# A change to a kernel

A Trainium2 kernel in raw Bass for eight cores. Each change is traced through the code before it is run; then its result is given, and at the end why.

## The inputs

From the reference program:

~~~python
kernel_name = 'mk_seq_postln_d4_jaxref_r8_7d17a3'
~~~

The reference program's inputs, by name, type and shape, before any split over the cores:

~~~text
L0_attn_x: float32 [16, 256, 128]
L0_attn_Wq: float32 [128, 128]
L0_attn_bq: float32 [128]
L0_attn_Wdown: float32 [128, 32]
L0_attn_bdown: float32 [32]
L0_attn_Wup: float32 [32, 256]
L0_attn_bup: float32 [256]
L0_attn_Wout: float32 [128, 128]
L0_attn_bout: float32 [128]
L0_ffn_wg1: float32 [128, 32]
L0_ffn_bg1: float32 [32]
L0_ffn_wg2: float32 [32, 8]
L0_ffn_w_in: float32 [8, 128, 256]
L0_ffn_w_out: float32 [8, 256, 128]
L1_attn_w_down_q: float32 [64, 128]
L1_attn_w_down_kv: float32 [64, 128]
L1_attn_w_up_q: float32 [1024, 64]
L1_attn_w_up_k: float32 [1024, 64]
L1_attn_w_up_v: float32 [1024, 64]
L1_attn_w_out: float32 [128, 1024]
L1_attn_ln_scale: float32 [128]
L1_attn_ln_bias: float32 [128]
L1_ffn_g_shared: float32 [128]
L1_ffn_W1_s: float32 [2, 128, 512]
L1_ffn_b1_s: float32 [2, 512]
L1_ffn_W2_s: float32 [2, 512, 128]
L1_ffn_b2_s: float32 [2, 128]
L1_ffn_g_routed: float32 [128]
L1_ffn_W1_r: float32 [8, 128, 512]
L1_ffn_b1_r: float32 [8, 512]
L1_ffn_W2_r: float32 [8, 512, 128]
L1_ffn_b2_r: float32 [8, 128]
L1_ffn_centroids: float32 [128, 8]
L2_attn_in_proj_w: float32 [512, 128]
L2_attn_conv_w: float32 [256, 4]
L2_attn_conv_b: float32 [256]
L2_attn_x_proj_w: float32 [40, 256]
L2_attn_dt_proj_w: float32 [256, 8]
L2_attn_dt_proj_b: float32 [256]
L2_attn_A_log: float32 [256, 16]
L2_attn_D: float32 [256]
L2_attn_out_proj_w: float32 [128, 256]
L2_ffn_shared_w1: float32 [512, 128]
L2_ffn_shared_w2: float32 [128, 512]
L2_ffn_experts_w1: float32 [8, 512, 128]
L2_ffn_experts_w2: float32 [8, 128, 512]
L2_ffn_gate_w: float32 [8, 128]
L3_attn_Wq: float32 [128, 128]
L3_attn_bq: float32 [128]
L3_attn_Wk: float32 [128, 128]
L3_attn_bk: float32 [128]
L3_attn_Wv: float32 [128, 128]
L3_attn_bv: float32 [128]
L3_attn_Wo: float32 [128, 128]
L3_attn_bo: float32 [128]
L3_ffn_w_gate: float32 [352, 128]
L3_ffn_w_up: float32 [352, 128]
L3_ffn_w_down: float32 [128, 352]
~~~

## The kernel

This version passes the check below. Parts that the changes do not touch are left out, as marked.

~~~python
from collections import namedtuple
from contextlib import ExitStack
import concourse.bass as bass
from concourse import mybir
F32, F32R, BF16 = mybir.dt.float32, mybir.dt.float32r, mybir.dt.bfloat16
ALU = mybir.AluOpType
ACT = mybir.ActivationFunctionType
AX = mybir.AxisListType
P = 128
NCORES = 8
SEQS, T, D = 16, 256, 128
S = SEQS // NCORES
NTOK = S * T
KC = T // P
NTILE = NTOK // P
# ... lines 16 to 19 left out
class Room(ExitStack):
# ... lines 21 to 23 left out
    def __call__(self, name, shape, dt=F32):
        return self.enter_context(self.nc.sbuf_tensor(f"{self.tag}_{name}", shape, dt, side=self.side))
class Chain:
    def __init__(self, eng, sem):
        self.eng, self.sem, self.k = eng, sem, 0
# ... lines 29 to 32 left out
def mm3(nc, out, wh, wl, xh, xl, start=True, stop=True):
    nc.tensor.matmul(out, wh, xh, start=start, stop=False)
    nc.tensor.matmul(out, wl, xh, start=False, stop=False)
    return nc.tensor.matmul(out, wh, xl, start=False, stop=stop)
class Tail:
# ... lines 38 to 41 left out
        def sem(name):
            return prog.semaphore(f"{room.tag}_{name}{s}")
# ... lines 44 to 60 left out
    def dve_low(self, dve):
        dve.wait_ge(self.xh_kept, 1)
        self.nc.vector.tensor_tensor(self.prog.XL[:, self.cols], self.turn_ps, self.prog.XH[:, self.cols].bitcast(F32),
# ... lines 64 to 67 left out
    def act(self, act):
        act.wait_ge(self.xt_ps, 1)
        act.activation(self.prog.XH[:, self.cols], self.turn_ps, ACT.Copy).then_inc(self.xh_kept, 1)
    def pe(self, pe):
        pe.wait_ge(self.x_done, 1)
        for t in range(KC):
            m = self.nc.tensor.transpose(self.turn_ps[:, t * P:(t + 1) * P], self.x[:, t, :], self.prog.idF[:])
        m.then_inc(self.xt_ps, 1)
class Program:
# ... lines 77 to 79 left out
    def build(self):
        nc = self.nc
        with ExitStack() as c:
            self.X = c.enter_context(nc.sbuf_tensor("X", [P, NTILE, D], F32))
            self.XH = c.enter_context(nc.sbuf_tensor("XH", [P, NTOK], F32R))
            self.XL = c.enter_context(nc.sbuf_tensor("XL", [P, NTOK], F32R))
            self.idF = c.enter_context(nc.sbuf_tensor("idF", [P, P], F32))
# ... lines 87 to 96 left out
            f0_setup, f0 = self.mixture(f0_room, "mlp", ACT.Gelu, 0, 2, turned=False)
# ... lines 98 to 102 left out
            f1_setup, f1 = self.mixture(f1_room, "sigmoid", ACT.Gelu, 2, 4, rms=True, biases=True)
# ... lines 104 to 110 left out
            f2_setup, f2 = self.mixture(f2_room, "logits", ACT.Silu, 1, 4, high_by="vector")
# ... lines 112 to 163 left out
    def load_x(self, first):
        nc, I = self.nc, self.ins
# ... lines 166 to 168 left out
        def sync(sp):
            sp.dma_start(xt_in, I["xt"]).then_inc(xt_loaded, 16)
            first.sync(sp)
            sp.dma_start(self.idF[:], I["ident"]).then_inc(self.x_loaded, 16)
# ... lines 173 to 177 left out
        def scalar(act):
            act.wait_ge(xt_loaded, 16)
            act.activation(self.XH[:], xt_in, ACT.Copy).then_inc(x_high, 1)
            first.scalar(act)
        def vector(dve):
            dve.wait_ge(x_high, 1)
            dve.tensor_tensor(self.XL[:], xt_in, self.XH[:].bitcast(F32), ALU.subtract).then_inc(self.x_low, 1)
            first.vector(dve)
        return Engines(sync, gpsimd, scalar, first.tensor, vector)
    def head_attention(self, sb):
        nc, I, ps = self.nc, self.ins, self.ps
        H, DH, DL = 16, 8, 32
        SCALE = 1.0 / float(DH) ** 0.5
        def sem(name):
            return self.semaphore("a0_" + name)
# ... lines 193 to 209 left out
        def setup_scalar(act):
            act.wait_ge(w_loaded, 32)
            act.activation(wh[:], w_in[:], ACT.Copy)
            act.activation(uh[:], up_in[:], ACT.Copy).then_inc(split, 1)
# ... lines 214 to 218 left out
        def main(load):
# ... lines 220 to 268 left out
            def scalar(act, ahead):
                load.scalar(act)
                act.wait_ge(loaded, LOADED)
                for s in range(S):
                    act.wait_ge(lat_ps[s], 1)
                    act.activation(lat_h[s][:], bB[s][0:DL, 0:T], ACT.Identity, bias=vec[0:DL, 2:3]).then_inc(lat_half[s], 1)
                for s in range(S):
                    act.wait_ge(v_ps[s], 1)
                    act.activation(qkv[s][:, 2, :], bB[s][:, T:2 * T], ACT.Identity, bias=vec[:, 5:6]).then_inc(v_done[s], 1)
                for s in range(S):
                    for t in range(KC):
                        act.wait_ge(tok_ps[s], t + 1)
                        act.activation(tok[s][:, t, 0:2, :, :].rearrange("p k h d -> p (k h d)"),
                                       (bA, bC)[t][s][:, 0:2 * D], ACT.Copy).then_inc(tok_kept[s], 1)
                for s in range(S):
                    for t in range(KC):
                        act.wait_ge(vtok_ps[s], t + 1)
                        act.activation(tok[s][:, t, 2, :, :].rearrange("p h d -> p (h d)"),
                                       (bA, bC)[t][s][:, 2 * D:3 * D], ACT.Copy).then_inc(vtok_kept[s], 1)
                ahead(act)
                for s in range(S):
                    for t in range(KC):
                        act.wait_ge(shifted[s], t + 1)
                        act.activation(pe_[s][:, t, :, :], s_[s][:, t, :, :], ACT.Exp, scale=SCALE).then_inc(exp_done[s], 1)
                for s in range(S):
                    act.wait_ge(ont_ps[s], 1)
                    act.activation(ot[s][:], bB[s][:, 0:T], ACT.Copy).then_inc(ont_kept[s], 1)
                for s in range(S):
                    tail[s].act(act)
            def tensor(pe, ahead):
# ... lines 299 to 302 left out
                for s in range(S):
                    xh, xl = self.XH[:, s * T:(s + 1) * T], self.XL[:, s * T:(s + 1) * T]
                    mm3(nc, bB[s][0:DL, 0:T], wh[:, 2 * D:NW], wl[:, 2 * D:NW], xh, xl).then_inc(lat_ps[s], 1)
                for s in range(S):
                    xh, xl = self.XH[:, s * T:(s + 1) * T], self.XL[:, s * T:(s + 1) * T]
                    mm3(nc, bA[s][:, 0:T], wh[:, 0:D], wl[:, 0:D], xh, xl)
                    mm3(nc, bA[s][:, T:2 * T], wh[:, D:2 * D], wl[:, D:2 * D], xh, xl).then_inc(q_ps[s], 1)
                for s in range(S):
                    pe.wait_ge(lat_split[s], 1)
                    for r, o_ in enumerate((bC[s][:, 0:T], bC[s][:, T:2 * T], bB[s][:, T:2 * T])):
                        m = mm3(nc, o_, uh[:, r * D:(r + 1) * D], ul[:, r * D:(r + 1) * D], lat_h[s][:], lat_l[s][:])
# ... lines 314 to 317 left out
                for s in range(S):
                    pe.wait_ge(qk_done[s], 2)
                    for t in range(KC):
                        for k in range(2):
                            m = nc.tensor.transpose((bA, bC)[t][s][:, k * D:(k + 1) * D], qkv[s][:, k, t * P:(t + 1) * P],
                                                    self.idF[:])
                        m.then_inc(tok_ps[s], 1)
                for s in range(S):
                    pe.wait_ge(v_done[s], 1)
                    for t in range(KC):
                        pe.wait_ge(tok_kept[s], t + 1)
                        nc.tensor.transpose((bA, bC)[t][s][:, 2 * D:3 * D], qkv[s][:, 2, t * P:(t + 1) * P],
                                            self.idF[:]).then_inc(vtok_ps[s], 1)
                for s in range(S):
                    pe.wait_ge(on_done[s], KC)
                    for t in range(KC):
                        m = nc.tensor.transpose(bB[s][:, t * P:(t + 1) * P],
                                                on[s][:, t, :, :].rearrange("p h d -> p (h d)"), self.idF[:])
# ... lines 336 to 384 left out
                        link(v.tensor_reduce(o[s][:, t, :, :],
                                             prod[s][:, t, :].rearrange("p (h d g) -> p h d g", h=H, d=DH), AX.X, ALU.add))
                        v.tensor_tensor(on[s][:, t, :, :], o[s][:, t, :, :],
                                        rec[s][:, t, :].unsqueeze(2).broadcast_to([P, H, DH]), ALU.mult).then_inc(on_done[s], 1)
                for s in range(S):
                    tail[s].dve_stats(dve, link)
                for s in range(S):
                    tail[s].dve_norm(dve)
                for s in range(S):
                    tail[s].dve_low(dve)
            return Engines(sync, gpsimd, scalar, tensor, vector)
        return setup, main
    def mixture(self, sb, router, act_fn, n_shared, ht, rms=False, biases=False, turned=True,
                high_by="scalar"):
        nc, I, ps, tag = self.nc, self.ins, self.ps, sb.tag
        NR = 8
        NE = n_shared + NR
# ... lines 402 to 416 stand in the diff
        rank = sb("rank", [P, NR])
        sel = sb("sel", [2 * GK, NR * P], F32R)
        G = sb("G", [P, NTILE, 2, GK])
        w_in = sb("w_in", [P, RAW, 2 * H])
        w_h, w_l = sb("w_h", [P, WR, 2 * H], F32R), sb("w_l", [P, WR, 2 * H], F32R)
        loads = [(wr_in, "wr"), (rank, "rank")]
        if router == "mlp":
            wg2, bg1 = sb("wg2", [32, NR]), sb("bg1", [32, 1])
            loads += [(wg2, "wg2"), (bg1, "bg1")]
        if biases:
            b1, b2 = sb("b1", [P, NE * ht]), sb("b2", [NE, P])
            loads += [(b1, "b1"), (b2, "b2")]
        if rms:
            gains = sb("gains", [P, 2])
            loads += [(gains, "gains")]
        first_loaded = [sem(f"first_expert_loaded{k}") for k in range(RAW)]
        wr_loaded, sel_loaded, wr_high, first_high, g_set = (sem("router_loaded"), sem("selectors_loaded"), sem("router_high"),
# ... lines 434 to 440 left out
        def setup_scalar(act):
            for e in range(EARLY):
                act.wait_ge(first_loaded[e], 16)
                act.activation(w_h[:, e, :], w_in[:, e, :], ACT.Copy).then_inc(first_high, 1)
            act.wait_ge(wr_loaded, 16 * len(loads))
            act.activation(wrh[:], wr_in[:], ACT.Copy).then_inc(wr_high, 1)
        def setup_vector(dve):
# ... lines 448 to 450 left out
            dve.wait_ge(wr_loaded, 16 * len(loads))
            nc.vector.tensor_copy(wrh[:], wr_in[:]).then_inc(wr_high, 1)
        def setup_gpsimd(pool):
            pool.dma_start(sel[:], I[f"{tag}_sel"]).then_inc(sel_loaded, 16)
            for e in range(EARLY):
                pool.wait_ge(first_high, e + 1)
                pool.tensor_tensor(w_l[:, e, :], w_in[:, e, :], w_h[:, e, :].bitcast(F32), ALU.subtract)
            pool.memset(G[:], 0.0).then_inc(g_set, 1)
            if n_shared:
                pool.wait_ge(g_set, 1)
                pool.memset(G[:, :, 0, 0:n_shared], 1.0)
            pool.wait_ge(wr_high, 1)
            pool.tensor_tensor(wrl[:], wr_in[:], wrh[:].bitcast(F32), ALU.subtract)
            pool.wait_ge(sel_loaded, 16)
        setup = Engines(setup_sync, setup_gpsimd, *((idle, idle, setup_vector) if high_by == "vector" else
                                                    (setup_scalar, idle, idle)))
        def main():
# ... lines 468 to 474 stand in the diff
                hid_r = sb("hid_r", [32, NB])
            if biases:
                gt = sb("gt", [NE, NB])
            if rms:
                st, mv, ve, rs, xn = (sb("st", [P, NTILE, 6]), sb("mv", [P, NTILE, 2]), sb("ve", [P, NTILE]),
                                      sb("rs", [P, NTILE]), sb("xn", [P, NTILE, D]))
                RH, RL = sb("RH", [P, 2, NB], F32R), sb("RL", [P, 2, NB], F32R)
            tail = [Tail(self, sb, s, ps[bH[s]][:, 0:T], ps[bH[s]][:, T:2 * T], gain=2.0 if rms else 1.0) for s in range(S)]
            hid_ps, hid_kept, v_ps = sem("router_hidden"), sem("router_hidden_kept"), sem("logits_ready")
            shifted, exp_done, g_done, once = sem("logits_shifted"), sem("scores_ready"), sem("gates_ready"), sem("dve_chain")
            gt_ps, gt_high, gt_low, bias_ps = sem("gatesT_ready"), sem("gates_high"), sem("gates_low"), sem("gated_biases")
# ... lines 486 to 492 stand in the diff
                sse, rrs, rn_done, rnt_ps, rh_done, rl_done = (sem("mean_squares"), sem("rms_rstd"), sem("rms_ready"),
                                                               sem("rmsT_ready"), sem("rms_high"), sem("rms_low"))
            def acc_count(r):
                return r + 1 if n_shared == 0 else r + 2
            def gate_at(r):
# ... lines 498 to 503 stand in the diff
                if rms:
                    g = 0 if e < n_shared else 1
                    return RH[:, g, :], RL[:, g, :]
                return self.XH[:], self.XL[:]
            def sync(sp, ahead):
                ahead(sp, slice(1, None))
                for e in range(RAW, NE):
                    if e - RAW >= EARLY:
                        sp.wait_ge(w_low, e - RAW - EARLY + 1)
                    sp.dma_start(w_in[:, e % RAW, :], I[f"{tag}_w"][e * P:(e + 1) * P, :]).then_inc(w_loaded[e % RAW], 16)
                ahead(sp, slice(1))
            def gpsimd(pool, ahead):
                def low(e):
                    pool.wait_ge(w_high, e - EARLY + 1)
                    pool.tensor_tensor(w_l[:, e % WR, :], w_in[:, e % RAW, :], w_h[:, e % WR, :].bitcast(F32),
                                       ALU.subtract).then_inc(w_low, 1)
                if rms:
                    pool.wait_ge(sse, 1)
                    pool.tensor_tensor(rs[:], ve[:], self.mhalf[:, 0:NTILE], ALU.pow).then_inc(rrs, 1)
                for e in range(NE):
# ... lines 524 to 526 left out
                    if acc_count(r) > 1 and 0 <= r < NR - 1:
                        pool.wait_ge(o_read, r + 1)
                        pool.wait_ge(acc_done, acc_count(r) - 1)
                        pool.tensor_tensor(acc[:], acc[:], tmp[:, r % 2, :], ALU.add).then_inc(acc_done, 1)
                    for k in range(e * ht, (e + 1) * ht):
                        ahead(pool, pieces(k))
                    if e == NE - EARLY - 1:
                        ahead(pool, slice(1))
                for s in range(S):
                    tail[s].pool(pool)
            def scalar(act, ahead):
                def split(e):
                    if e >= RAW:
                        act.wait_ge(w_loaded[e % RAW], 16 * (e // RAW))
                    if e >= WR:
                        act.wait_ge(o_ps, (e - WR + 1) * ht)
                    act.activation(w_h[:, e % WR, :], w_in[:, e % RAW, :], ACT.Copy).then_inc(w_high, 1)
                if router == "mlp":
                    act.wait_ge(hid_ps, 1)
                    act.activation(hid_r[:], ps[bR][0:32, :], ACT.Gelu, bias=bg1[:, 0:1]).then_inc(hid_kept, 1)
                act.wait_ge(shifted, 1)
                act.activation(te[:], ta[:], ACT.Sigmoid if router == "sigmoid" else ACT.Exp).then_inc(exp_done, 1)
# ... lines 549 to 562 stand in the diff
                        m = act.activation(gst_hi[GK:2 * GK, :], ps[bR][GK:2 * GK, :], ACT.Copy)
                        if biases:
                            m = act.activation(gt[:], ps[bR][0:NE, :], ACT.Copy)
                        m.then_inc(gt_high, 1)
                    for r in range(NR):
                        if gate_at(r) == k:
# ... lines 569 to 575 stand in the diff
                    if n_shared and k == n_shared * ht + LAG - 1:
                        if biases:
                            act.wait_ge(bias_ps, 1)
                        else:
                            act.wait_ge(o_ps, n_shared * ht)
                        act.activation(acc[:], ps[bO[0]][:], ACT.Copy).then_inc(acc_done, 1)
                ahead(act, slice(1))
                for s in range(S if turned else 0):
                    tail[s].act(act)
            def tensor(pe, ahead):
                if router == "mlp":
# ... lines 587 to 603 stand in the diff
                    if j == 0:
                        if e >= EARLY:
                            pe.wait_ge(w_low, e - EARLY + 1)
# ... lines 607 to 613 stand in the diff
                def gates_turned():
                    pe.wait_ge(g_done, 1)
                    for t in range(NTILE):
                        m = nc.tensor.transpose(ps[bR][0:2 * GK, t * P:(t + 1) * P], G[:, t, :, :].rearrange("p u k -> p (u k)"),
                                                self.idF[:])
                    m.then_inc(gt_ps, 1)
# ... lines 620 to 630 stand in the diff
                    pe.wait_ge(h_split, k + 1)
                    first, final = j == 0, j == ht - 1
                    if r < 0:
                        bank, first = bO[0], k == 0
                        final = k == n_shared * ht - 1 and not biases
                    else:
                        bank = bO[(r + (n_shared > 0)) % 2]
                        if first and r == 1 and n_shared:
                            pe.wait_ge(acc_done, 1)
                        elif first and r >= 2:
                            pe.wait_ge(o_read, r - 1)
                    s = slice(H + j * P, H + (j + 1) * P)
                    mm3(nc, ps[bank][:], w_h[:, e % WR, s], w_l[:, e % WR, s], hh[:, k % HR, :], hl[:, k % HR, :],
                        start=first, stop=final).then_inc(o_ps, 1)
                    if biases and k == n_shared * ht - 1:
                        pe.wait_ge(gt_high, 1)
                        nc.tensor.matmul(ps[bank][:], b2[:], gt[:], start=False, stop=True).then_inc(bias_ps, 1)
                for k in range(NU + LAG):
                    if k < NU:
                        hidden(k)
                    if k == GT:
                        gates_turned()
                    for r in range(NR):
                        if gate_at(r) == k:
                            gate(r)
                    if k >= LAG:
                        outward(k - LAG)
                    if k == NU - 1:
                        ahead(pe, slice(1))
                pe.wait_ge(acc_done, acc_count(NR - 2))
                for s in range(S):
                    pe.wait_ge(last_gated, s + 1)
                    for t in range(KC):
                        cols = slice(s * T + t * P, s * T + (t + 1) * P)
                        out = tail[s].out_ps[:, t * P:(t + 1) * P]
                        nc.tensor.matmul(out, acc[:, cols], self.idF[:], start=True, stop=False)
                        m = nc.tensor.matmul(out, tmp[:, (NR - 1) % 2, cols], self.idF[:], start=False, stop=True)
                    m.then_inc(tail[s].y_ps, 1)
                for s in range(S if turned else 0):
                    tail[s].pe(pe)
            def vector(dve, ahead):
                v = nc.vector
                link = Chain(dve, once)
                def wide(m):
                    return m[:].unsqueeze(2).broadcast_to([P, NTILE, NR])
                def choose(vals, out):
                    link(v.tensor_reduce(m1[:], vals[:], AX.X, ALU.max))
                    link(v.tensor_tensor(tb_[:], vals[:], wide(m1), ALU.is_equal))
                    link(v.tensor_tensor(tb_[:], tb_[:], rank[:].unsqueeze(1).broadcast_to([P, NTILE, NR]), ALU.mult))
                    link(v.tensor_reduce(m2[:], tb_[:], AX.X, ALU.max))
# ... lines 681 to 687 stand in the diff
                        link(v.tensor_copy(V[:], logits))
                        link(v.tensor_reduce(m1[:], V[:], AX.X, ALU.max))
                        m = v.tensor_tensor(ta[:], V[:], wide(m1), ALU.subtract)
                    m.then_inc(shifted, 1)
                def choose_first():
                    dve.wait_ge(exp_done, 1)
                    if router == "mlp":
                        link(v.tensor_reduce(m1[:], te[:], AX.X, ALU.add))
                        link(v.reciprocal(m2[:], m1[:]))
                        link(v.tensor_tensor(te[:], te[:], wide(m2), ALU.mult))
                    choose(V if router == "logits" else te, s1)
                def choose_second():
                    vals = V if router == "logits" else te
                    link(v.scalar_tensor_tensor(ta[:].rearrange("p t r -> p (t r)"), s1[:].rearrange("p t r -> p (t r)"), -3e38,
                                                vals[:].rearrange("p t r -> p (t r)"), ALU.mult, ALU.add))
                    choose(ta, s2)
                    link(v.tensor_tensor(s1[:], s1[:], s2[:], ALU.add))
                def set_gates():
                    link(v.tensor_tensor(ta[:], te[:], s1[:], ALU.mult))
                    if router != "mlp":
                        link(v.tensor_reduce(m1[:], (te if router == "sigmoid" else ta)[:], AX.X, ALU.add))
# ... lines 709 to 713 left out
                def low_gates():
                    dve.wait_ge(gt_high, 1)
                    v.tensor_tensor(gst[GK:2 * GK, :], ps[bR][GK:2 * GK, :], gst_hi[GK:2 * GK, :].bitcast(F32),
                                    ALU.subtract).then_inc(gt_low, 1)
                def gated(r):
                    dve.wait_ge(gbc_kept, r + 1)
                    dve.wait_ge(o_ps, (n_shared + r + 1) * ht)
                    out = acc[:] if acc_count(r) == 1 else tmp[:, r % 2, :]
                    if r >= 2 and acc_count(r - 2) > 1:
                        dve.wait_ge(acc_done, acc_count(r - 2))
                    src = ps[bO[(r + (n_shared > 0)) % 2]]
                    if r == NR - 1:
                        for s in range(S):
                            cols = slice(s * T, (s + 1) * T)
                            v.tensor_tensor(out[:, cols], src[:, cols], gsb[:, r % 2, cols], ALU.mult).then_inc(last_gated, 1)
                        return
                    v.tensor_tensor(out, src[:], gsb[:, r % 2, :], ALU.mult).then_inc(o_read, 1)
                    if acc_count(r) == 1:
                        dve.wait_ge(o_read, r + 1)
                        dve.sem_inc(acc_done, 1)
                def gate_experts(k):
                    for r in range(NR):
                        if gated_at(r) == k:
# ... lines 737 to 743 stand in the diff
                    link(v.tensor_tensor(st[:, :, 0], mv[:, :, 0], mv[:, :, 0], ALU.mult))
                    v.tensor_tensor(ve[:], ve[:], st[:, :, 0], ALU.add).then_inc(sse, 1)
                keep_logits()
                if rms:
                    dve.wait_ge(rrs, 1)
                    for t in range(NTILE):
                        m = v.tensor_scalar(xn[:, t, :], self.X[:, t, :], rs[:, t:t + 1], None, ALU.mult)
                    m.then_inc(rn_done, 1)
                choose_first()
# ... lines 753 to 766 stand in the diff
                    if k == n_shared:
                        choose_second()
                    if k == n_shared + 1:
                        set_gates()
                    if k == GT:
                        low_gates()
                    ahead(dve, pieces(k))
                    if k == NU - 1:
                        gate_experts(k)
                ahead(dve, slice(1))
                for s in range(S):
                    tail[s].dve_stats(dve, link)
                for s in range(S):
                    tail[s].dve_norm(dve)
                for s in range(S if turned else 0):
                    tail[s].dve_low(dve)
            return Engines(sync, gpsimd, scalar, tensor, vector)
        return setup, main
    def latent_attention(self, sb):
        nc, I, ps = self.nc, self.ins, self.ps
# ... lines 787 to 790 left out
        HPB = 4
# ... lines 792 to 802 left out
        def sem(name):
            return self.semaphore("a1_" + name)
# ... lines 805 to 808 left out
        sel = sb("sel", [P, HPB, T])
# ... lines 810 to 813 left out
        def setup_sync(sp):
            for n in range(NUP):
                sp.dma_start(up_in[:, n, :], I["a1_up"][:, n * WU:(n + 1) * WU]).then_inc(up_loaded[n], 16)
            for dst, src in ((wd_in, "a1_wd"), (wout, "a1_wout"), (ln, "a1_ln"), (cs, "a1_cs"), (sel, "a1_sel")):
                sp.dma_start(dst[:], I[src]).then_inc(loaded, 16)
        def setup_scalar(act):
            for n in range(NUP):
                act.wait_ge(up_loaded[n], 16)
                act.activation(UH[:, n, :], up_in[:, n, :], ACT.Copy).then_inc(up_high, 1)
            act.wait_ge(loaded, 80)
            act.activation(wdh[:], wd_in[:], ACT.Copy).then_inc(wd_high, 1)
# ... lines 825 to 837 left out
        def main():
            st, mv, ve, rs = sb("st", [P, NTILE, 6]), sb("mv", [P, NTILE, 2]), sb("ve", [P, NTILE]), sb("rs", [P, NTILE])
            hh, hl = sb("hh", [P, NTOK], F32R), sb("hl", [P, NTOK], F32R)
# ... lines 841 to 852 left out
            xn, hf = pt[:, 0, :], pt[:, 1, :]
# ... lines 854 to 891 left out
            def gpsimd(pool, ahead):
                pool.wait_ge(ve_done, 1)
                pool.tensor_tensor(rs[:], ve[:], self.mhalf[:, 0:NTILE], ALU.pow).then_inc(rs_done, 1)
# ... lines 895 to 915 left out
            def scalar(act, ahead):
                for j in range(0, RQK, HPB // HPC):
                    act.activation(KH[:, j:j + HPB // HPC, :, :].rearrange("p j u t -> p (j u) t"), sel[:], ACT.Copy)
                for i in range(S):
                    act.wait_ge(hf_done, i + 1)
                    act.activation(hh[:, i * T:(i + 1) * T], hf[:, i * T:(i + 1) * T], ACT.Copy).then_inc(hh_done, 1)
                for i in range(S):
                    act.wait_ge(c_ps, i + 1)
                    act.activation(C[:, :, i * T:(i + 1) * T], ps[bLAT[i]][:].rearrange("p (r t) -> p r t", r=2),
                                   ACT.Copy).then_inc(ch_done, 1)
                def exp(n):
# ... lines 927 to 929 left out
                    act.activation(pt[:, n % NP, :], ps[bST[n % 2]][:], ACT.Exp, scale=SCALE).then_inc(exp_done, 1)
                def high(g, r):
# ... lines 932 to 935 left out
                    for u, rows in enumerate(HEAD_ROWS):
                        h = act.activation((QH, KH)[r][rows, g % RQK, u, :], qk[rows, m % RT, :], ACT.Copy)
                    h.then_inc(hi_done, 1)
                    if r:
                        if g >= RKC:
                            act.wait_ge(klow_done, g - RKC + 1)
                        act.activation(kc[:, g % RKC, :], qk[:, m % RT, :], ACT.Copy).then_inc(kc_done, 1)
                def turned(w):
# ... lines 944 to 948 left out
                    act.activation(ot[:, j:j + 2, :], ps[bOT[i]][:].rearrange("p (j t) -> p j t", j=2),
                                   ACT.Copy).then_inc(ot_kept, 1)
                act.wait_ge(zeroed, 2)
                for c in range(STEPS):
# ... lines 953 to 961 left out
                    if batch_at(c) is not None:
# ... lines 963 to 967 left out
                        for u, rows in enumerate(MAX_ROWS):
                            m = act.activation(QL[rows, j:j + 2, u, :], ps[bM][0:MR, 0:T].unsqueeze(1).broadcast_to([MR, 2, T]),
                                               ACT.Copy)
                        m.then_inc(nm_kept, 1)
                    for i, k, half in values_at(c):
# ... lines 973 to 976 left out
                        act.activation(va[:, k, half * 8:(half + 1) * 8, 0:DH], ps[bank][:].rearrange("p (h d) -> p h d", d=DH),
                                       ACT.Copy).then_inc(v_kept, 1)
# ... lines 979 to 987 left out
            def tensor(pe, ahead):
                issued = {"values": 0, "turns": 0}
                pe.wait_ge(xn_done, 1)
                for t in range(NTILE):
                    m = nc.tensor.transpose(ps[bPRE][:, t * P:(t + 1) * P], xn[:, t * P:(t + 1) * P], self.idF[:])
                m.then_inc(xnt_ps, 1)
                for i in range(S):
                    pe.wait_ge(hl_done, i + 1)
                    cols = slice(i * T, (i + 1) * T)
                    for r in range(2):
                        w = slice(r * P, (r + 1) * P)
                        m = mm3(nc, ps[bLAT[i]][:, r * T:(r + 1) * T], wdh[:, w], wdl[:, w], hh[:, cols], hl[:, cols])
# ... lines 1000 to 1012 left out
                def values(i, k, half):
# ... lines 1014 to 1016 left out
                    elif half:
# ... lines 1018 to 1039 left out
                def turn_maxima(b):
                    pe.wait_ge(max_done, HPB * (b + 1))
                    for t in range(KC):
                        m = nc.tensor.transpose(ps[bM][0:MR, t * P:(t + 1) * P], negm[:, b, t, :], self.idF[:])
                    m.then_inc(nm_ps, 1)
                def scores(g, u):
# ... lines 1046 to 1052 left out
                    for k in range(KC):
                        out, kt = ps[bST[n % 2]][:, k * T:(k + 1) * T], slice(k * P, (k + 1) * P)
                        m = mm3(nc, out, KH[:, j, u, kt], KL[:, j, kt], QH[:, j, u, :], QL[:, j, u, :])
# ... lines 1056 to 1069 left out
                def turn_heads(w):
# ... lines 1071 to 1079 left out
                    for e in range(2):
                        j = 2 * w % NJ + e
                        for t in range(KC):
                            m = nc.tensor.transpose(ps[bOT[i]][:, e * T + t * P:e * T + (t + 1) * P],
                                                    o[:, t, 2 * j:2 * j + 2, :].rearrange("p h d -> p (h d)"), self.idF[:])
# ... lines 1085 to 1134 left out
            def vector(dve, ahead):
                v = nc.vector
                link = Chain(dve, chain)
                self.norm_stats(link, self.X, st, mv, ve[:], NTILE, LN_EPS).then_inc(ve_done, 1)
                dve.wait_ge(rs_done, 1)
                for t in range(NTILE):
                    m = v.tensor_scalar(xn[:, t * P:(t + 1) * P], self.X[:, t, :], mv[:, t, 0:1], rs[:, t:t + 1], ALU.subtract, ALU.mult)
                m.then_inc(xn_done, 1)
                dve.wait_ge(xnt_ps, 1)
                for i in range(S):
                    cols = slice(i * T, (i + 1) * T)
                    v.tensor_scalar(hf[:, cols], ps[bPRE][:, cols], ln[:, 0:1], ln[:, 1:2], ALU.mult, ALU.add).then_inc(hf_done, 1)
                for i in range(S):
                    cols = slice(i * T, (i + 1) * T)
                    dve.wait_ge(hh_done, i + 1)
                    v.tensor_tensor(hl[:, cols], hf[:, cols], hh[:, cols].bitcast(F32), ALU.subtract).then_inc(hl_done, 1)
# ... lines 1151 to 1216 left out
    def selective_scan(self, sb):
        nc, I, ps = self.nc, self.ins, self.ps
        NST, KCONV, NCH = 16, 4, 2
        NB = NTOK
        NQ = NST * NCH
        RA, RD, RH, RC = 6, 3, 4, 3
        DT = slice(64, 96)
        def sem(name):
            return self.semaphore("m2_" + name)
        w_in, wh, wl = sb("w_in", [P, 4 * P]), sb("wh", [P, 4 * P], F32R), sb("wl", [P, 4 * P], F32R)
        xp_w, dt_w, out_w = sb("xp_w", [P, NCH, P]), sb("dt_w", [P, NCH * P]), sb("out_w", [P, NCH, D])
        sel = sb("sel", [64, 2 * NST * P], F32R)
# ... lines 1229 to 1236 left out
        def setup_scalar(act):
            act.wait_ge(w_loaded, 16)
            act.activation(wh[:], w_in[:], ACT.Copy).then_inc(w_high, 1)
        def setup_gpsimd(pool):
            pool.dma_start(sel[:], I["m2_sel"]).then_inc(sel_loaded, 16)
# ... lines 1242 to 1246 left out
        def main():
            sz, xt, delta, dx, cv = (sb(n, [P, NCH, NB]) for n in ("sz", "xt", "delta", "dx", "cv"))
            bc, bc_hi, dbl = sb("bc", [64, NB], F32R), sb("bc_hi", [64, NB], F32R), sb("dbl", [P, NB])
            ab, en, rl, one, lw = (sb(n, [P, NCH, NB]) for n in ("abs", "en", "relu", "one", "log"))
            dA, dbu, h, hc, cs = (sb(n, [P, k, NB]) for n, k in (("dA", RA), ("dbu", RD), ("h", RH), ("hc", RC), ("cs", 2)))
            y = sb("gated", [P, NCH, NB])
# ... lines 1253 to 1266 left out
            def gpsimd(pool, ahead):
                ahead(pool)
                for q in range(NQ):
# ... lines 1270 to 1274 left out
                    pool.tensor_tensor(hc[:, q % RC, :], h[:, q % RH, :], cs[:, n % 2, :], ALU.mult).then_inc(hc_done, 1)
                for s in range(S):
                    tail[s].pool(pool)
            def scalar(act, ahead):
# ... lines 1279 to 1281 left out
                for k in range(NCH):
                    act.wait_ge(conv_done, k + 1)
                    act.activation(xt[:, k, :], cv[:, k, :], ACT.Silu, bias=cvec[:, k, 0:1]).then_inc(xt_done, 1)
                act.wait_ge(dbl_ps, 1)
                act.activation(dbl[DT, :], ps[bDBL][DT, :], ACT.Copy).then_inc(dt_kept, 1)
                act.activation(bc[0:32, :], ps[bDBL][0:32, :], ACT.Copy)
                act.activation(bc_hi[32:64, :], ps[bDBL][32:64, :], ACT.Copy).then_inc(bc_kept, 1)
                act.activation(am[:, 0, :], a_log[:, 0, :], ACT.Exp)
                ahead(act)
                for k in range(NCH):
                    act.wait_ge(dp_ps, k + 1)
                    act.activation(ab[:, k, :], ps[bDP[k]][:], ACT.Abs, bias=cvec[:, k, 1:2]).then_inc(ab_done, 1)
                for k in range(NCH):
                    act.wait_ge(ab_done, k + 1)
                    act.activation(en[:, k, :], ab[:, k, :], ACT.Exp, scale=-1.0).then_inc(en_done, 1)
                for k in range(NCH):
                    act.activation(rl[:, k, :], ps[bDP[k]][:], ACT.Relu, bias=cvec[:, k, 1:2]).then_inc(rl_done, 1)
                for k in range(NCH):
                    act.wait_ge(en_done, k + 1)
                    act.activation(lw[:, k, :], en[:, k, :], ACT.Ln, bias=1.0).then_inc(lw_done, 1)
                act.activation(am[:, 1, :], a_log[:, 1, :], ACT.Exp).then_inc(a_exp, 1)
                act.wait_ge(a_neg, 1)
                for q in range(NQ):
# ... lines 1305 to 1309 left out
                    act.activation(dA[:, q % RA, :], delta[:, k, :], ACT.Exp, scale=am[:, k, n:n + 1]).then_inc(dA_done, 1)
                    if k == 0:
# ... lines 1312 to 1314 left out
                        act.activation(cs[:, n % 2, :], ps[bC[n % 2]][:], ACT.Copy).then_inc(c_kept, 1)
                for s in range(S):
                    tail[s].act(act)
            def tensor(pe, ahead):
                for bank, k in ((bX[0], 0), (bX[1], 1), (bZ[0], 2), (bZ[1], 3)):
                    s = slice(k * P, (k + 1) * P)
                    mm3(nc, ps[bank][:], wh[:, s], wl[:, s], self.XH[:], self.XL[:]).then_inc(xz_ps, 1)
# ... lines 1322 to 1331 left out
                def broadcast(n):
                    if n >= 2:
                        pe.wait_ge(dbu_done, 2 * n - 2)
                    elif n == 1:
                        pe.wait_ge(bc_kept, 1)
                    nc.tensor.matmul(ps[bB[n % 2]][:], sel[:, n * P:(n + 1) * P], bc[:], start=True, stop=True).then_inc(b_ps, 1)
                    if n >= 2:
                        pe.wait_ge(c_kept, n - 1)
                    nc.tensor.matmul(ps[bC[n % 2]][:], sel[:, (NST + n) * P:(NST + n + 1) * P], bc[:], start=True,
# ... lines 1341 to 1344 left out
                for q in range(NQ):
# ... lines 1346 to 1349 left out
                    nc.tensor.matmul(ps[bY[k]][:], self.idF[:], hc[:, q % RC, :], start=(n == 0),
# ... lines 1351 to 1361 left out
            def vector(dve, ahead):
# ... lines 1363 to 1406 left out
                for q in range(NQ):
# ... lines 1408 to 1411 left out
                    if q >= RH:
                        dve.wait_ge(hc_done, q - RH + 1)
                    for s in range(S):
                        r = slice(s * T, (s + 1) * T)
                        m = v.tensor_tensor_scan(h[:, q % RH, r], dA[:, q % RA, r], dbu[:, q % RD, r], 0.0, ALU.mult, ALU.add)
# ... lines 1417 to 1433 left out
    def window_attention(self, sb):
        nc, I, ps = self.nc, self.ins, self.ps
# ... lines 1436 to 1439 left out
        def sem(name):
            return self.semaphore("a3_" + name)
# ... lines 1442 to 1455 left out
        def setup_scalar(act):
            act.wait_ge(w_loaded, 16)
            act.activation(wh[:], w_in[:], ACT.Copy).then_inc(w_high, 1)
# ... lines 1459 to 1465 left out
        def main():
# ... lines 1467 to 1495 left out
            def scalar(act, ahead):
                for s in range(S):
                    act.wait_ge(qk_ps[s], 1)
                    act.activation(q[s][:], bA[s][:, 0:T], ACT.Identity, bias=vec[:, 0:1])
                    act.activation(kp[s][:, W - 1:], bA[s][:, T:2 * T], ACT.Identity, bias=vec[:, 1:2]).then_inc(qk_kept[s], 1)
                for s in range(S):
                    act.wait_ge(v_ps[s], 1)
                    act.activation(vp[s][:, W - 1:], bB[s][:, 0:T], ACT.Identity, bias=vec[:, 2:3]).then_inc(v_kept[s], 1)
                for s in range(S):
                    act.wait_ge(shifted[s], 1)
                    act.activation(e[s][:], e[s][:], ACT.Exp, scale=SCALE).then_inc(exp_done[s], 1)
                ahead(act)
            def tensor(pe, ahead):
                ahead(pe)
                for s in range(S):
                    xh, xl = self.XH[:, s * T:(s + 1) * T], self.XL[:, s * T:(s + 1) * T]
                    mm3(nc, bA[s][:, 0:T], wh[:, 0:D], wl[:, 0:D], xh, xl)
                    mm3(nc, bA[s][:, T:2 * T], wh[:, D:2 * D], wl[:, D:2 * D], xh, xl).then_inc(qk_ps[s], 1)
                for s in range(S):
                    xh, xl = self.XH[:, s * T:(s + 1) * T], self.XL[:, s * T:(s + 1) * T]
                    mm3(nc, bB[s][:, 0:T], wh[:, 2 * D:], wl[:, 2 * D:], xh, xl).then_inc(v_ps[s], 1)
# ... lines 1517 to 1521 left out
                for s in range(S):
                    pe.wait_ge(den_done[s], 1)
                    for t in range(KC):
                        mm = nc.tensor.matmul(bD[s][:, t * H:(t + 1) * H], den[s][:, t * P:(t + 1) * P], self.idF[:, 0:P:DH],
                                              start=True, stop=True)
                    mm.then_inc(dent_ps[s], 1)
                for s in range(S):
                    pe.wait_ge(rec_done[s], 1)
                    for t in range(KC):
                        mm = nc.tensor.matmul(bD[s][:, T + t * P:T + (t + 1) * P],
                                              recw[s][:, t, :, :].rearrange("p h d -> p (h d)"), self.idF[:],
# ... lines 1533 to 1583 left out
    def fp4_mlp(self, sb):
        nc, I, ps = self.nc, self.ins, self.ps
# ... lines 1586 to 1596 left out
        def sem(name):
            return self.semaphore("f3_" + name)
# ... lines 1599 to 1606 left out
        am, sc, rsc = (both(sb, n, [P, NH // BL]) for n in ("absmax", "scale", "rscale"))
# ... lines 1608 to 1684 left out
        def main():
# ... lines 1686 to 1713 left out
            def scalar(act, ahead):
# ... lines 1715 to 1717 left out
                act.activation(wg[:], ps[1][:, 0:NIP], ACT.Copy)
                act.activation(wu[:], ps[2][:, 0:NIP], ACT.Copy)
                act.activation(wd[:], ps[3][:, 0:NIP].rearrange("p (c d) -> p c d", c=NCH), ACT.Copy).then_inc(w_kept, 1)
                def input_turned(s):
                    act.wait_ge(xqt_ps[s], 1)
                    act.activation(xqt[s][:], bank[s][0][:, 0:T], ACT.Copy).then_inc(xqt_kept[s], 1)
# ... lines 1724 to 1736 left out
                for s in range(S):
                    act.wait_ge(hqt_ps[s], 1)
                    act.activation(hqt[s][:, 0:2, :], bank[s][0][:].rearrange("p (c t) -> p c t", c=2), ACT.Copy)
                    act.activation(hqt[s][:, 2, :], bank[s][1][:, 0:T], ACT.Copy).then_inc(hqt_kept[s], 1)
            def tensor(pe, ahead):
                for k in range(3):
                    for j in range(NCH):
                        col = slice((k * NCH + j) * P, (k * NCH + j + 1) * P)
                        m = nc.tensor.transpose(ps[k + 1][:, j * P:(j + 1) * P], wq[:, col], self.idF[:])
                m.then_inc(w_t, 1)
                def turn_input(s):
                    pe.wait_ge(q_done[s], 1)
                    for t in range(KC):
                        m = nc.tensor.transpose(bank[s][0][:, t * P:(t + 1) * P], xq[s][:, t, :], self.idF[:])
# ... lines 1751 to 1765 left out
                for s in range(S):
                    pe.wait_ge(q_done[s], 2)
                    for k in range(NCH):
                        for t in range(KC):
                            o_ = bank[s][k // 2][:, (k % 2) * T + t * P:(k % 2) * T + (t + 1) * P]
                            m = nc.tensor.transpose(o_, hq[s][:, t, k * P:(k + 1) * P], self.idF[:])
# ... lines 1772 to 1817 left out
def layout_weights(inp):
# ... lines 1819 to 1847 left out
    for tag, shared in (("f0", 0), ("f1", 2), ("f2", 1)):
        a[tag + "_rank"] = np.broadcast_to(np.arange(8, 0, -1).astype(np.float32), (P, 8))
        sel = np.zeros((2, 32, 8, P), np.float32)
        for r in range(8):
            sel[:, shared + r, r] = 1
        a[tag + "_sel"] = sel.reshape(64, 8 * P)
# ... lines 1854 to 1875 left out
    sel = np.zeros((P, 4, T), np.float32)
    for n in range(4):
        sel[(P // 2 if n % 2 == 0 else 0) + n, n] = 1
    a["a1_sel"] = sel
# ... lines 1880 to 1887 left out
    sel = np.zeros((64, 32, P), np.float32)
    for n in range(32):
        sel[n, n] = sel[32 + n, n] = 1
    halves = lambda w: w.reshape(2, P, -1).transpose(1, 0, 2)
    a["m2_xp"], a["m2_dt"], a["m2_sel"] = xp, dtw, sel.reshape(64, -1)
# ... lines 1893 to 1918 left out
~~~

## The check

Each version is built for the chip and then run in the instruction-level simulator with its race detector on. The run must end, and the outputs must be finite and agree with the reference within bounds. A version can fail by a data race, a semaphore race, a deadlock, NaN or inf, wrong values, a read of memory that it has not written, or a refusal by the build. The simulator fills memory that was never written with NaN and refuses most reads of bytes that still belong to an earlier tile.

## Change 1, to the kernel above

~~~diff
--- before.py
+++ after.py
@@ -402,15 +402,16 @@
         H = ht * P
         NU = NE * ht
         NB = NTOK
-        HP, HR = 3, 4
+        HP, HR = 4, 4
         small = H <= 2 * P
         RAW, WR = (4, 4) if small else (3, 3)
         EARLY = WR - 1
-        LAG = 2
+        LAG = 3
         GT = 3 if n_shared == 0 else n_shared * ht - 1
         GK = 32
         R = 32 if router == "mlp" else NR
-        bH, bO, bG, bR = (0, 1, 2), (3, 4), (5, 6), 7
+        bH, bO, bG, bR = (0, 1, 2, 6), (3, 4), 5, 7
+        bV = bG if router == "mlp" else bR
         def sem(name):
             return self.semaphore(f"{tag}_{name}")
         wr_in, wrh, wrl = sb("wr_in", [P, R]), sb("wrh", [P, R], F32R), sb("wrl", [P, R], F32R)
@@ -468,7 +469,6 @@
             V, ta, te, tb_, s1, s2 = (sb(n, [P, NTILE, NR]) for n in ("V", "ta", "te", "tb", "s1", "s2"))
             m1, m2 = sb("m1", [P, NTILE]), sb("m2", [P, NTILE])
             gst, gst_hi = sb("gst", [2 * GK, NB], F32R), sb("gst_hi", [2 * GK, NB], F32R)
-            hf = sb("hf", [P, HP, NB])
             hh, hl = sb("hh", [P, HR, NB], F32R), sb("hl", [P, HR, NB], F32R)
             gsb, tmp, acc = sb("gsb", [P, 2, NB]), sb("tmp", [P, 2, NB]), sb("acc", [P, NB])
             if router == "mlp":
@@ -486,7 +486,8 @@
             w_loaded = [sem(f"expert_loaded{k}") for k in range(RAW)]
             w_high, w_low = sem("expert_high"), sem("expert_low")
             gbc_ps, gbc_kept = sem("gate_broadcast"), sem("gate_kept")
-            h_ps, h_act, h_high, h_split, o_ps, o_read = (sem("hidden_ready"), sem("hidden_activated"), sem("hidden_high"),
+            h_ps, h_act, h_high, h_high_act, h_split, o_ps, o_read = (sem("hidden_ready"), sem("hidden_activated"),
+                                                          sem("hidden_high"), sem("hidden_high_by_scalar"),
                                                           sem("hidden_split"), sem("out_step"), sem("out_gated"))
             acc_done, last_gated = sem("acc_done"), sem("last_expert_gated")
             if rms:
@@ -498,6 +499,10 @@
                 return max((n_shared + r) * ht, GT + 1 + r)
             def gated_at(r):
                 return min(max((n_shared + r + 1) * ht - 1 + LAG, gate_at(r)), NU - 1)
+            def rounded_by_scalar(k):
+                return ht == 4 and k % ht == 3
+            def scalar_rounded(k):
+                return sum(rounded_by_scalar(n) for n in range(k + 1))
             def pieces(k):
                 return slice(k // 3, k // 3 + 1) if k and k % 3 == 0 else slice(0)
             def x_parts(e):
@@ -549,14 +554,17 @@
                 if rms:
                     act.wait_ge(rnt_ps, 1)
                     for g in range(2):
-                        act.activation(RH[:, g, :], ps[bG[0]][:], ACT.Copy, scale=gains[:, g:g + 1]).then_inc(rh_done, 1)
+                        act.activation(RH[:, g, :], ps[bG][:], ACT.Copy, scale=gains[:, g:g + 1]).then_inc(rh_done, 1)
                 for k in range(NU):
                     e, j = divmod(k, ht)
                     act.wait_ge(h_ps, k + 1)
-                    if k >= HP:
-                        act.wait_ge(h_split, k - HP + 1)
-                    act.activation(hf[:, k % HP, :], ps[bH[k % HP]][:], act_fn,
-                                   bias=b1[:, k:k + 1] if biases else 0.0).then_inc(h_act, 1)
+                    hidden = ps[bH[k % HP]][:]
+                    act.activation(hidden, hidden, act_fn, bias=b1[:, k:k + 1] if biases else 0.0).then_inc(h_act, 1)
+                    if rounded_by_scalar(k):
+                        act.wait_ge(h_act, k + 1)
+                        if k >= HR:
+                            act.wait_ge(o_ps, k - HR + 1)
+                        act.activation(hh[:, k % HR, :], hidden, ACT.Copy).then_inc(h_high_act, 1)
                     if k == GT:
                         act.wait_ge(gt_ps, 1)
                         act.activation(gst[0:GK, :], ps[bR][0:GK, :], ACT.Copy)
@@ -569,7 +577,7 @@
                             act.wait_ge(gbc_ps, r + 1)
                             if r >= 2:
                                 act.wait_ge(o_read, r - 1)
-                            act.activation(gsb[:, r % 2, :], ps[bG[r % 2]][:], ACT.Copy).then_inc(gbc_kept, 1)
+                            act.activation(gsb[:, r % 2, :], ps[bG][:], ACT.Copy).then_inc(gbc_kept, 1)
                     if j == min(2, ht - 1) and e + EARLY < NE:
                         split(e + EARLY)
                     ahead(act, pieces(k))
@@ -587,17 +595,17 @@
                     mm3(nc, ps[bR][0:32, :], wrh[:], wrl[:], self.XH[:], self.XL[:]).then_inc(hid_ps, 1)
                     pe.wait_ge(hid_kept, 1)
                     for t in range(NTILE):
-                        m = nc.tensor.matmul(ps[bG[1]][:, t * NR:(t + 1) * NR], hid_r[:, t * P:(t + 1) * P], wg2[:],
+                        m = nc.tensor.matmul(ps[bV][:, t * NR:(t + 1) * NR], hid_r[:, t * P:(t + 1) * P], wg2[:],
                                              start=True, stop=True)
                 else:
                     for t in range(NTILE):
                         tile = slice(t * P, (t + 1) * P)
-                        m = mm3(nc, ps[bG[1]][:, t * NR:(t + 1) * NR], self.XH[:, tile], self.XL[:, tile], wrh[:], wrl[:])
+                        m = mm3(nc, ps[bV][:, t * NR:(t + 1) * NR], self.XH[:, tile], self.XL[:, tile], wrh[:], wrl[:])
                 m.then_inc(v_ps, 1)
                 if rms:
                     pe.wait_ge(rn_done, 1)
                     for t in range(NTILE):
-                        m = nc.tensor.transpose(ps[bG[0]][:, t * P:(t + 1) * P], xn[:, t, :], self.idF[:])
+                        m = nc.tensor.transpose(ps[bG][:, t * P:(t + 1) * P], xn[:, t, :], self.idF[:])
                     m.then_inc(rnt_ps, 1)
                 def hidden(k):
                     e, j = divmod(k, ht)
@@ -607,7 +615,7 @@
                         if rms and e in (0, n_shared):
                             pe.wait_ge(rl_done, 1 if e == 0 else 2)
                     if k >= HP:
-                        pe.wait_ge(h_act, k - HP + 1)
+                        pe.wait_ge(h_split, k - HP + 1)
                     s = slice(j * P, (j + 1) * P)
                     xh, xl = x_parts(e)
                     mm3(nc, ps[bH[k % HP]][:], w_h[:, e % WR, s], w_l[:, e % WR, s], xh, xl).then_inc(h_ps, 1)
@@ -620,11 +628,11 @@
                 def gate(r):
                     if r == 0:
                         pe.wait_ge(gt_low, 1)
-                    if r >= 2:
-                        pe.wait_ge(gbc_kept, r - 1)
-                    elif rms and r == 0:
+                    if r >= 1:
+                        pe.wait_ge(gbc_kept, r)
+                    elif rms:
                         pe.wait_ge(rl_done, 2)
-                    nc.tensor.matmul(ps[bG[r % 2]][:], sel[:, r * P:(r + 1) * P], gst[:], start=True, stop=True).then_inc(gbc_ps, 1)
+                    nc.tensor.matmul(ps[bG][:], sel[:, r * P:(r + 1) * P], gst[:], start=True, stop=True).then_inc(gbc_ps, 1)
                 def outward(k):
                     e, j = divmod(k, ht)
                     r = e - n_shared
@@ -681,7 +689,7 @@
                     link(v.tensor_tensor(out[:], tb_[:], wide(m2), ALU.is_equal))
                 def keep_logits():
                     dve.wait_ge(v_ps, 1)
-                    logits = ps[bG[1]][:, 0:NTILE * NR].rearrange("p (t r) -> p t r", t=NTILE)
+                    logits = ps[bV][:, 0:NTILE * NR].rearrange("p (t r) -> p t r", t=NTILE)
                     if router == "sigmoid":
                         m = v.tensor_copy(ta[:], logits)
                     else:
@@ -737,7 +745,7 @@
                             gated(r)
                 def rms_low(g):
                     dve.wait_ge(rh_done, 2)
-                    v.scalar_tensor_tensor(RL[:, g, :], ps[bG[0]][:], gains[:, g:g + 1], RH[:, g, :].bitcast(F32),
+                    v.scalar_tensor_tensor(RL[:, g, :], ps[bG][:], gains[:, g:g + 1], RH[:, g, :].bitcast(F32),
                                            ALU.mult, ALU.subtract).then_inc(rl_done, 1)
                 if rms:
                     link(self.norm_stats(link, self.X, st, mv, ve[:], NTILE, 1.1920929e-07))
@@ -753,14 +761,21 @@
                 if rms:
                     rms_low(0)
                 for k in range(NU):
-                    dve.wait_ge(h_act, k + 1)
-                    if k >= HR:
-                        dve.wait_ge(o_ps, k - HR + 1)
-                    v.tensor_copy(hh[:, k % HR, :], hf[:, k % HP, :]).then_inc(h_high, 1)
+                    hidden = ps[bH[k % HP]][:]
+                    if not rounded_by_scalar(k):
+                        dve.wait_ge(h_act, k + 1)
+                        if k >= HR:
+                            dve.wait_ge(o_ps, k - HR + 1)
+                        v.tensor_copy(hh[:, k % HR, :], hidden).then_inc(h_high, 1)
                     if k < NU - 1:
                         gate_experts(k)
-                    dve.wait_ge(h_high, k + 1)
-                    v.tensor_tensor(hl[:, k % HR, :], hf[:, k % HP, :], hh[:, k % HR, :].bitcast(F32),
+                    if rounded_by_scalar(k):
+                        dve.wait_ge(h_high_act, scalar_rounded(k))
+                        if k >= HR:
+                            dve.wait_ge(o_ps, k - HR + 1)
+                    else:
+                        dve.wait_ge(h_high, k + 1 - scalar_rounded(k))
+                    v.tensor_tensor(hl[:, k % HR, :], hidden, hh[:, k % HR, :].bitcast(F32),
                                     ALU.subtract).then_inc(h_split, 1)
                     if k == 0 and rms:
                         rms_low(1)
~~~

### Trace

1. Hunks in order.
 - HP 3→4 and LAG 2→3. bH is banks 0,1,2,6; bG is only bank 5; the new bV is bank 5 for "mlp", else bank 7 (bR).
 - SBUF tile `hf` goes. Semaphore `h_high_act` is added.
 - Helpers `rounded_by_scalar` (ht 4, k%4==3) and `scalar_rounded` are added.
 - RMS reads move to ps[5].
 - The activation runs in place in PSUM. For rounded k ScalarE also writes hh.
 - The gate copy reads ps[5]. Logits go to bV and the rms transposes to ps[5].
 - PE `hidden` waits h_split instead of h_act. `gate` waits gbc_kept r for r≥1.
 - VectorE reads logits from bV and hidden from PSUM, with split waits.

2. Sizes. f0: ht 2, NE 8, NU 16, GT 3, RAW=WR=4, EARLY 3. f1: ht 4, NE 10, NU 40, GT 7, WR 3, EARLY 2. f2: ht 4, NE 9, NU 36, GT 3. HR stays 4, so for ht 4 the rounded k always uses hh slot 3, which ScalarE alone writes; VectorE writes slots 0–2.

3. Operand legality. `act.activation(hidden, hidden, ...)` reads and writes PSUM as fp32. The Trainium skill's PSUM page allows 4-byte writes there by ScalarE. The copy into `hh` has one PSUM input. The subtract has PSUM `hidden` and SBUF `hh`, so one PSUM tensor input, within that page's limit. GpSimd must not touch PSUM; its printed lines use w_in, w_h, acc and tmp, never hidden. The hunks cover the uses of `hf` in ScalarE and VectorE.

4. Is a hidden bank overwritten while still read? PE at k≥4 has `pe.wait_ge(h_split, k - HP + 1)`. At k=4 that is h_split 1, the completed subtract of k=0, the last reader of bank 0. For k=7 (bank 6) it is h_split 4, the subtract of k=3, which waited `h_high_act, scalar_rounded(k)` = 1, so ScalarE's copy of k=3 is finished too. The old h_act wait would have been too early, and it has been replaced.

5. Do ScalarE and VectorE collide in one bank? For k=3 ScalarE activates bank 6 in place, waits `h_act, k + 1` on its own write, then copies. VectorE skips its copy and first touches bank 6 after h_high_act 1. For k=4 VectorE waits h_act 5 first. Meanwhile PE and ScalarE are on other banks. No overlap.

6. Counts. `h_high, k + 1 - scalar_rounded(k)`: k=2 gives 3; k=4 gives 4 (indices 0,1,2,4); k=38 in f1 gives 39-9=30, and there are 39-9 nonrounded. h_high_act at k=39 is 10. For ht 2 the helper is always false, so the wait is k+1. Each of h_act, h_high_act and h_high has one incrementing engine.

7. hh and hl slot reuse. ScalarE at k=7 waits `o_ps, k - HR + 1` = 4, outward(3) done. VectorE before hl at k=7 waits o_ps 4 as well. PE's outward(k) waits h_split k+1, which follows both hh and hl. Covered.

8. Single gate bank 5. gate(r), r≥1, waits `gbc_kept, r`: the copy of gate r-1 is finished. gate(0) waits gt_low; in f1 also rl_done 2, after VectorE's rms_low(1) read, whose rh_done 2 followed both ScalarE reads. In f0 the logits in bank 5 are read by keep_logits, upstream of g_done and then gt_low. Safe in each configuration.

9. Logits in bank 7 for f1 and f2. Next writer is gates_turned, after `pe.wait_ge(g_done, 1)`. VectorE sets the gates from selections that need the logits already read, though the g_done increment itself is in left-out lines. f1's rms transposes sit in bank 5, a different one. The logit matmuls read all of XH and XL, and prior tails read turn_ps to make those; the code that runs one layer after another is left out, so banks 6 and 7 of the previous layer cannot be proved on the printed lines alone, but the data flow points to finished readers.

10. Deadlock with LAG 3, ht 4. At PE iteration k: hidden(k) needs h_split k-3, outward(k-3) needs h_split k-2. VectorE step k needs o_ps k-3, that is outward(k-4) from iteration k-1. ScalarE's rounding wait is the same count. Both are older.
 split at act step 4e+2 waits o_ps 4e = outward(4e-1), PE iteration 4e+2, which needs h_split 4e: VectorE step 4e-1, already fed by act step 4e-1. Not circular.

11. Gates, ht 4. gate_at(r)=4(n+r); ScalarE waits o_read r-1, that is gated(r-2) at VectorE step 4(n+r)-2, which needs o_ps 4(n+r-1), from PE iteration 4(n+r)-2. Earlier again. gated steps are ≡2 mod 4, so never before the rounded wait; the final step NU-1 runs after hl.
 GT in f2, k=3: PE waits g_done from VectorE step 2; ScalarE then waits gt_ps after h_high_act; VectorE low_gates waits gt_high after hl. PE gate(0) at k=4. Ordered.

12. ht 2, the tight case. gate_at = 4,5,6,7,8,10,12,14; gated_at = 4,6,8,10,12,14,15,15. At k=8 ScalarE waits o_read 3 (gated 2), and VectorE runs gated(2) at step 8 too. It needs h_act 9 (issued earlier in that act step), gbc_kept 3 (act step 6), and o_ps 6 = outward(5), PE iteration 8, where gate(4) needs gbc_kept 4 (act step 7) and outward(5) needs h_split 6. It resolves. k=10,12,14 have the same form, with acc_done from GpSimd's earlier additions.
 split at act step 2e+1 waits o_ps 2e from PE iteration 2e+2. Any gate there needs the copy of an act step ≤2e+1, and the copy precedes split in the step. hidden(2e+2) needs w_low of expert e+1, split at act step 2(e-2)+1 or in setup. gate(0) at iteration 4 needs gt_low from VectorE step 3, which precedes nothing stuck. No cycle.

13. Shared experts into acc. f1: act k=8+2=10 waits bias_ps 1; outward(7) is PE iteration 10 and needs h_split 8. f2: act k=6 waits o_ps 4, outward(3) at iteration 6. r=0 uses bO[1] during the copy of bO[0]; r=1 waits acc_done 1. The shifted index matches.

14. End. At PE iterations 16–18 of f0, outward(13..15) need h_split 14..16, reached before gate_experts(15). outward(14), r=7, waits o_read 6, from gated(5) at step 14. Tails reuse banks 0 and 1 after last_gated, and PE has waited h_split NU in outward. GpSimd's left-out loop lines 524–526 are not seen; its printed o_read waits are met two steps into the next expert, while the next low result is needed later.

15. Space falls by `hf`; one semaphore is added per mixture, and the allocator is left out. Fp32 in PSUM keeps the values of the former fp32 tile.

16. Weighing: no fault found. The riskiest new access is the in-place hidden data in a PSUM bank that PE reuses, closed by `pe.wait_ge(h_split, k - HP + 1)`; next is the single bG, closed by `pe.wait_ge(gbc_kept, r)`. What remains open is unseen setup code and the semaphore budget. The forecast is a pass.

Verdict before the run: it passes the check (chance of passing: 85 in 100).

### Result

The version passed the check. It also gave the right result on a Trainium2 chip.

## Why change 1 passed

A near version failed with a semaphore race:

~~~text
SemaphoreRace: Activation (I-2844) increments semaphore 138:f1_hidden_high from 3 to 4 and is not ordered after DVE (I-3433)'s wait for it >= 1, which can be met by DVE (I-3431) (incremented it to 1) and also by this update: on hardware the wait may pass after either.
~~~

From that version to this one:

~~~diff
--- before.py
+++ after.py
@@ -487,5 +487,6 @@
             w_high, w_low = sem("expert_high"), sem("expert_low")
             gbc_ps, gbc_kept = sem("gate_broadcast"), sem("gate_kept")
-            h_ps, h_act, h_high, h_split, o_ps, o_read = (sem("hidden_ready"), sem("hidden_activated"), sem("hidden_high"),
+            h_ps, h_act, h_high, h_high_act, h_split, o_ps, o_read = (sem("hidden_ready"), sem("hidden_activated"),
+                                                          sem("hidden_high"), sem("hidden_high_by_scalar"),
                                                           sem("hidden_split"), sem("out_step"), sem("out_gated"))
             acc_done, last_gated = sem("acc_done"), sem("last_expert_gated")
@@ -501,4 +502,6 @@
             def rounded_by_scalar(k):
                 return ht == 4 and k % ht == 3
+            def scalar_rounded(k):
+                return sum(rounded_by_scalar(n) for n in range(k + 1))
             def pieces(k):
                 return slice(k // 3, k // 3 + 1) if k and k % 3 == 0 else slice(0)
@@ -562,5 +565,5 @@
                         if k >= HR:
                             act.wait_ge(o_ps, k - HR + 1)
-                        act.activation(hh[:, k % HR, :], hidden, ACT.Copy).then_inc(h_high, 1)
+                        act.activation(hh[:, k % HR, :], hidden, ACT.Copy).then_inc(h_high_act, 1)
                     if k == GT:
                         act.wait_ge(gt_ps, 1)
@@ -767,7 +770,10 @@
                     if k < NU - 1:
                         gate_experts(k)
-                    dve.wait_ge(h_high, k + 1)
-                    if rounded_by_scalar(k) and k >= HR:
-                        dve.wait_ge(o_ps, k - HR + 1)
+                    if rounded_by_scalar(k):
+                        dve.wait_ge(h_high_act, scalar_rounded(k))
+                        if k >= HR:
+                            dve.wait_ge(o_ps, k - HR + 1)
+                    else:
+                        dve.wait_ge(h_high, k + 1 - scalar_rounded(k))
                     v.tensor_tensor(hl[:, k % HR, :], hidden, hh[:, k % HR, :].bitcast(F32),
                                     ALU.subtract).then_inc(h_split, 1)
~~~

The easiest place to break was the handover of the rounded half `hh`. In f1 and f2 two engines now write it: VectorE for most k, ScalarE for k % 4 == 3.

In the near version both incremented `h_high`, and VectorE waited `k + 1`. Its message gives f1: ScalarE's update from 3 to 4, which is k=3, is not ordered after VectorE's wait for >= 1, which is k=0.

The printed waits agree. ScalarE's k=3 copy needs `h_act` 4, which it raises itself, and `hidden(3)` skips the `h_split` wait because 3 < HP = 4. So the update can land before VectorE's own k=0 increment, and that wait could then pass with `hh` unfinished.

The message shows the fault: an increment that could meet a wait which does not count it must be ordered after that wait, or after the increments that the wait counts. ScalarE's update is ordered after neither. Of the two counts, ScalarE now raises only `h_high_act`, awaited with `scalar_rounded(k)` (1 at k=3). VectorE raises only `h_high`, awaited with `k + 1 - scalar_rounded(k)` (4 at k=4). Each count has one incrementing engine.

PSUM bank reuse is kept by `pe.wait_ge(h_split, k - HP + 1)`: `hidden(4)` waits for the subtract of k=0, the last reader of bank 0. A version with the old wait is not run.

The trace in hindsight. Step 6 decided it: "Each of h_act, h_high_act and h_high has one incrementing engine", with counts that recount correctly (30 at k=38, 10 at k=39 in f1). It did not say what a shared count would do. Steps 4 and 8 close the PSUM reuse.

A false step is step 1, "RMS reads move to ps[5]". `bG[0]` was already bank 5, so only the indexing changed, and the same holds for the step's "the rms transposes to ps[5]". What left bank 6 was the logits, to bank 7 in f1 and f2 and to bank 5 in f0, and the broadcasts of odd gates, to bank 5.

Step 9 rested partly on left-out lines for `g_done` and the previous layer's banks, step 14 on the unseen GpSimd lines, step 15 on the allocator. The simulator pass settles these for the check; the chip result was reported separately.

To carry over. When a change hands some iterations of a producer to a second engine, check whether both increment the semaphore whose running count the consumer awaits; unless each increment that a wait does not count is ordered after that wait or after the increments it counts, give each engine its own count and recompute every threshold.
